# A change to a kernel

A Trainium2 kernel in raw Bass. Each change is traced through the code before it is run; then its result is given, and at the end why.

## The inputs

The reference program's inputs, by name, type and shape:

~~~text
x: float32 [8, 256, 256]
ctx_1024: float32 [8, 120, 256]
L0_ffn_w1_w: float32 [1024, 256]
L0_ffn_w1_s: float32 [1024]
L0_ffn_w2_w: float32 [1024, 256]
L0_ffn_w2_s: float32 [1024]
L0_ffn_h1_w: float32 [1024, 1024]
L0_ffn_h1_s: float32 [1024]
L0_ffn_h2_w: float32 [1024, 1024]
L0_ffn_h2_s: float32 [1024]
L0_ffn_w3_w: float32 [256, 1024]
L0_ffn_w3_s: float32 [256]
~~~

## The kernel

This version passes the check below. Parts that the changes do not touch are left out, as marked.

~~~python
import concourse.bass as bass
from concourse import mybir
from contextlib import ExitStack
NB = 8
TB = 256
D = 256
S = 120
F = 1024
NT = 4
TT = 512
NC = 2
EPS = 1e-5
NP = 7
ORDER = {0: (0, 5, 1, 2, 3, 4, 6), 1: (0, 1, 2, 3, 4, 5, 6)}
FRESH = {0: (0, 1), 1: (0, 1, 5)}
BLOCK = {0: 0, 5: 1, 6: 3}
STORED = {2: 0, 3: 1, 4: 2, 1: 3}
FILLED = {(0, 0): 0, (0, 1): 28, (0, 2): 56, (1, 0): 72, (1, 1): 100, (1, 2): 128, (2, 0): 144}
ENTRIES = {(0, 0): 0, (0, 1): 7, (0, 2): 14, (1, 0): 15, (1, 1): 22, (1, 2): 29}
RING = 8
WRING = 3
TURN = ((4, 5, 6, 7, 0, 1), (6, 7, 0, 1, 4, 5))
TURN0 = (6, 7, 0, 1, 4, 5)
FIRST = (0, 1, 4, 5)
SETS = ((6, 7, 0, 1), (2, 3, 4, 5))
SPIN = (18, 1, 1, 2)
def xattn_ffn(nc, x, ctx_tok, ctx_feat, w12, h1, h2, w3, cols, s3, out):
    f32, f32r, u16, i32 = mybir.dt.float32, mybir.dt.float32r, mybir.dt.uint16, mybir.dt.int32
    bf16 = mybir.dt.bfloat16
    ALU, ACT = mybir.AluOpType, mybir.ActivationFunctionType
    AX = mybir.AxisListType
    ctx = ExitStack()
    with ctx:
        def sb(name, shape, dt, where=ctx):
            return where.enter_context(nc.sbuf_tensor(name, shape, dt))
        def sem(name):
            return ctx.enter_context(nc.semaphore(name))
        ident = sb("ident", [128, 128], f32)
# ... lines 39 to 61 left out
            gX = sb("gX", [128, 2, TB], f32, early)
            gSL = sb("gSL", [128, TB], f32, early)
            gA = sb("gA", [128, 8, TB], f32, early)
            gB = sb("gB", [128, 8, TB], f32, early)
            gy = sb("gy", [128, 2, D], f32, early)
        xs = sb("xs", [128, 16, D], f32)
        H = [sb("H0", [128, 8, 2, TT], f32), sb("H1", [128, 8, 2, TT], f32)]
        TR = sb("TR", [128, RING, 2, TT], f32r)
        WR = [sb(f"WR{i}", [128, 4 * 512], f32r) for i in range(WRING)]
        W12 = sb("W12", [128, 2, 2, 2, 512], f32r)
        X = sb("X", [128, 2, 2, 2, TT], f32r)
        SLY = sb("SLY", [128, 4, TT], f32)
        SL, Y = SLY[:, 0:2, :], SLY[:, 2:4, :]
        ct = sb("ct", [128, 2, 2, D], f32)
        cf = sb("cf", [128, 2, 2, 2, S], f32)
        xn = [sb(f"xn{i}", [128, 2, 2, D], f32) for i in range(2)]
        xt = sb("xt", [128, 2, 2, TB], f32)
        gl = sb("gl", [S, 2, TB], f32)
        hh = sb("hh", [S, 2, TB], f32)
        st = sb("st", [128, 2, 4, 2, 9], f32)
        mv = sb("mv", [128, 2, 4, 2, 2], f32)
        rs = sb("rs", [128, 2, 4, 2], f32)
        wS = {n: nc.dram_tensor(f"blocks_{n}", [len(STORED), 128, 4, 512], bf16, kind="Internal").ap() for n in ("h1", "h2")}
        P = [ctx.enter_context(nc.psum_tensor(f"P{i}", [128, 512], f32)) for i in range(8)]
        s_x0 = [sem("s_in0a"), sem("s_in0b")]
        s_x = [sem(f"s_in{b}") for b in range(NB)]
        s_cf = [sem(f"s_cf{t}") for t in range(NT)]
        s_ct = [sem(f"s_ct{t}") for t in range(NT)]
        e_cf, e_ct = sem("e_cf"), sem("e_ct")
        s_sc, s_s3 = sem("s_sc"), sem("s_s3")
        s_w12 = [sem(f"s_w12{i}") for i in range(2)]
        s_raw = [sem(f"s_raw{i}") for i in range(4)]
        s_comb = sem("s_comb")
        s_S = [sem(f"s_S{i}") for i in range(4)]
        s_w = [sem(f"s_w{i}") for i in range(WRING)]
        s_chk = [sem(f"s_chk{i}") for i in range(4)]
        s_id, s_one, s_mh, s_eps, s_pad = sem("s_id"), sem("s_one"), sem("s_mh"), sem("s_eps"), sem("s_pad")
        s_st = [sem("s_st1"), sem("s_st2")]
        s_mv = [sem("s_mv1"), sem("s_mv2")]
        s_rs = [sem("s_rs1"), sem("s_rs2")]
        s_xn = [sem("s_xn1"), sem("s_xn2")]
        s_tr = [sem("s_tr1"), sem("s_tr2")]
        s_xt, s_gl, s_X0 = sem("s_xt"), sem("s_gl"), sem("s_X0")
        s_s, s_o = sem("s_s"), sem("s_o")
        e_mv, e_rs, e_xn, e_tr, e_xt, e_s = (sem(f"e_{n}") for n in ("mv", "rs", "xn", "tr", "xt", "s"))
        e_gl, e_h, e_o, e_x2, e_X0 = (sem(f"e_{n}") for n in ("gl", "h", "o", "x2", "X0"))
        s_h, s_x2, s_X1 = sem("s_h"), sem("s_x2"), sem("s_X1")
        s_mm1, s_sl, s_g = sem("s_mm1"), sem("s_sl"), sem("s_g")
        s_td, s_hi, s_lo, s_tf, s_pre = sem("s_td"), sem("s_hi"), sem("s_lo"), sem("s_tf"), sem("s_pre")
        s_p, s_sn, s_cd, s_ge = sem("s_p"), sem("s_sn"), sem("s_cd"), sem("s_ge")
        s_m4, s_y, s_y2, s_out = sem("s_m4"), sem("s_y"), sem("s_y2"), sem("s_out")
        s_ab, s_fl, s_fp, s_ft = sem("s_ab"), sem("s_fl"), sem("s_fp"), sem("s_ft")
        g_w, g_in, g_out = sem("g_w"), sem("g_in"), sem("g_out")
        g_st, g_mv, g_ve, g_rs, g_xn, g_tr = (sem(f"g_{n}") for n in ("st", "mv", "ve", "rs", "xn", "tr"))
        g_xt, g_s, g_gl, g_h, g_o, g_x2 = (sem(f"g_{n}") for n in ("xt", "s", "gl", "h", "o", "x2"))
        g_m, g_sl, g_A, g_B, g_C, g_m3, g_y, g_y2 = (sem(f"g_{n}") for n in ("m", "sl", "A", "B", "C", "m3", "y", "y2"))
        x_v = x.rearrange("(b p j) d -> b p j d", j=2, p=128)
        out_v = out.rearrange("(b p j) d -> b p j d", j=2, p=128)
        def side(b):
            return P[2 + b % 2]
        def piece(j):
            return P[(2, 5)[j]]
        def half_done(eng, j, early, n, late):
            if j == 0:
                eng.wait_ge(early, n)
            else:
                eng.wait_ge(late, 1)
        def gate_no(t, m, p=1):
            return 8 * p + m if t == 0 else 8 + 8 * t + m
        def bank1(t, i, p=1):
            return P[(TURN0 if (t, p) == (0, 0) else TURN[t % 2])[i % 6]]
        def tokens1(t, p):
            return slice(p * TB, (p + 1) * TB) if t == 0 else slice(0, TT)
        def nth(L, s):
            return ORDER[L].index(s)
        def fill(c, L, s, kk):
            return FILLED[c, L] + 4 * nth(L, s) + kk
        def fill4(c, half, k):
            return FILLED[c, 2] + 8 * (1 - half) + k
        def source(c, L):
            return H[(c + L) % 2]
        def target(c, L):
            return H[(c + L + 1) % 2]
        def layer_no(c, L):
            return 2 * c + L
        def bank(c, L, s, m):
            if L == 0 and s in (0, 5):
                return P[FIRST[m]]
            return P[SETS[(s + L) % 2][m]]
        def entry(c, L, s):
            return ENTRIES[c, L] + nth(L, s)
        def product_done(eng, c, L, s, m):
            if m < 3:
                eng.wait_ge(s_p, 3 * (7 * layer_no(c, L) + nth(L, s)) + m + 1)
            else:
                eng.wait_ge(s_tf, fill(c, L, s, 3) + 1)
        def consumed(eng, t, i, p=1):
            eng.wait_ge((s_sl, s_g)[i % 2], gate_no(t, i // 2, p) + 1)
        def consumed_last(eng, t, n):
            consumed(eng, t, max(i for i in range(16) if TURN[t % 2][i % 6] == n))
        KEPT = {0: 0, 1: 4, 2: 8}
        ADDED = {(0, 0): 0, (0, 1): 8, (1, 0): 20, (1, 1): 28}
        TOTAL = {(0, 1): 0, (1, 1): 4, (0, 0): 8}
        def kept(eng, c, L, s, m):
            eng.wait_ge(s_sn, 12 * layer_no(c, L) + KEPT[s] + m + 1)
        def added(eng, c, L, blk, m):
            eng.wait_ge(s_cd, ADDED[c, L] + TOTAL[blk] + m + 1)
        def weights_in(eng, r):
            eng.wait_ge(s_w[r % WRING], 16 * (r // WRING + 1))
        GELU = ({(0, 0): 0, (0, 1): 4, (1, 1): 8, (1, 0): 12}, {(0, 1): 0, (1, 1): 4, (0, 0): 8, (1, 0): 12})
        def gelu_done(eng, c, L, k, half):
            eng.wait_ge(s_ge, 16 * (2 * c + L) + GELU[L][k // 4, half] + k % 4 + 1)
        def source_ready(eng, c, L, k, half):
            if L == 0:
                eng.wait_ge(s_g, gate_no(2 * c + half, k) + 1)
            else:
                gelu_done(eng, c, 0, k, half)
        PLAIN = {0: (0, 0), 3: (1, 1), 5: (1, 0)}
        SUMS = {1: ((0, 1), (0, 0), (0, 0), 0), 2: ((1, 1), (0, 0), (0, 0), 4), 6: ((1, 0), (0, 0), (0, 0), 8),
                4: ((1, 1), (0, 1), (0, 1), 12)}
        def tile(buf, block, kk):
            return buf[:, 4 * block[0] + kk, block[1], :]
        PAIRS = ((0, 0), (0, 1), (1, 1), (1, 0))
        def raw(p):
            L, a = PAIRS[p]
            return H[L][:, 4 * a:4 * a + 4, 1, :].bitcast(bf16)
        def raw_left(eng, p):
            eng.wait_ge(s_S[p], 16)
        def operand(c, L, s, kk):
            return tile(source(c, L), PLAIN[s] if s in PLAIN else SUMS[s][2], kk)
        TESTS = 22
        BESIDE = {(0, 0, 2): (0,), (0, 0, 6): (1, 2), (0, 1, 0): (3,), (0, 1, 1): (4,), (0, 1, 2): (5,),
# ... lines 194 to 197 left out
        def beside(c, L, s):
            return BESIDE.get((c, L, s), ())
        def tested(i):
            if i < 9:
                n = 2 + i % 2
            elif i < 13:
                n = 1 - i % 2
            else:
                n = (2, 3, 0, 1)[(i - 13) % 4]
            if n >= 2:
                return (SL, Y)[n - 2].rearrange("p a t -> p (a t)")
            return (xn[0], xt)[n][:, :, :, :].rearrange("p a b d -> p (a b d)")
        def reuse(eng, r):
            c, L = max(at for at, n in ENTRIES.items() if n <= r)
            if L < 2:
                eng.wait_ge(s_tf, FILLED[c, L] + 4 * (r - ENTRIES[c, L]) + 4)
            else:
                eng.wait_ge(s_tf, FILLED[c + 1, 0])
        block = ctx.enter_context(nc.Block())
        @block.sync
        def _(eng):
            def load_x(b):
                eng.dma_start(xs[:, 2 * b:2 * b + 2, :], x_v[b]).then_inc(s_x[b], 16)
            def load_cf(t):
                if t >= 2:
                    eng.wait_ge(s_s, 2 * (t - 1))
                eng.dma_start(cf[:, t % 2, :, :, :], ctx_feat[:, t, :, :, :]).then_inc(s_cf[t], 16)
            def load_ct(t):
                if t >= 2:
                    eng.wait_ge(s_o, 2 * (t - 1))
                eng.dma_start(ct[:, t % 2, :, :], ctx_tok[:, 2 * t:2 * t + 2, :]).then_inc(s_ct[t], 16)
            def sums_out(p):
                eng.wait_ge(s_comb, 4 * (p + 1))
                L, a = PAIRS[p]
                dst = wS[("h1", "h2")[L]][:, :, 2 * a:2 * a + 2, :].rearrange("s p k o -> p s (k o)")
                eng.dma_start(dst, raw(p)).then_inc(s_S[p], 16)
            def load_check(i):
                if i in (0, 1, 13, 14):
                    eng.wait_ge(s_g, gate_no(1 if i < 2 else 3, 7) + 1)
                elif i in (9, 10):
                    eng.wait_ge(s_s, 8)
                elif i < 13:
                    eng.wait_ge(s_fl, i - 1)
                else:
                    eng.wait_ge(s_fl, i - 3)
                if i < 4:
                    eng.dma_start(tested(i), w12[:, i // 2, i % 2, :, :].rearrange("p k o -> p (k o)")).then_inc(s_chk[i % 4], 16)
                elif i < 6:
                    eng.dma_start(tested(i).rearrange("p (k o) -> p k o", k=4), w3[:, 4 * (i - 4):4 * (i - 3), :]).then_inc(s_chk[i % 4], 16)
                else:
                    k, blks = divmod((i - 6) % 8, 2)
                    eng.dma_start(tested(i).rearrange("p (k o) -> p k o", k=2),
                                  (h1, h2)[(i - 6) // 8][:, k, 2 * blks:2 * blks + 2, :]).then_inc(s_chk[i % 4], 16)
            for j in range(2):
                eng.dma_start(xs[:, j, :], x_v[0, :, j, :]).then_inc(s_x0[j], 16)
            eng.dma_start(cf[:, 0, 0, :, :], ctx_feat[:, 0, 0, :, :]).then_inc(e_cf, 16)
            load_x(1)
            eng.dma_start(ct[:, 0, 0, :], ctx_tok[:, 0, :]).then_inc(e_ct, 16)
            eng.dma_start(cf[:, 0, 1, :, :], ctx_feat[:, 0, 1, :, :]).then_inc(s_cf[0], 16)
            eng.dma_start(ct[:, 0, 1, :], ctx_tok[:, 1, :]).then_inc(s_ct[0], 16)
            load_x(2)
            eng.dma_start(sc[:, :], cols).then_inc(s_sc, 16)
            eng.wait_ge(s_w12[0], 16)
            load_x(3)
            eng.wait_ge(s_w12[1], 16)
            load_cf(1)
            load_ct(1)
            load_x(4)
            load_x(5)
            load_cf(2)
            load_ct(2)
            sums_out(0)
            load_x(6)
            load_x(7)
            sums_out(1)
            load_cf(3)
            load_ct(3)
            sums_out(2)
            sums_out(3)
            eng.dma_start(s3b[:, :], s3.broadcast_to([128, D])).then_inc(s_s3, 16)
            for i in range(9):
                load_check(i)
            for q in range(4):
                eng.wait_ge(s_y2, q + 1)
                b = (2, 3, 0, 1)[q]
                eng.dma_start(out_v[b], xs[:, 2 * b:2 * b + 2, :]).then_inc(s_out, 16)
            for i in range(9, TESTS):
                load_check(i)
            for q in range(2):
                eng.wait_ge(s_y2, 4 + q + 1)
                eng.dma_start(out_v[6 + q], xs[:, 12 + 2 * q:14 + 2 * q, :]).then_inc(s_out, 16)
            for j in range(4):
                eng.wait_ge(s_y2, 6 + j + 1)
                eng.dma_start(out_v[4 + j // 2, :, j % 2, :], xs[:, 8 + j, :]).then_inc(s_out, 16)
            eng.wait_ge(s_ft, 1)
            v = eng.value_load(ft[0:1, 0:1].bitcast(i32))
            with eng.If(v != 0):
                eng.wait_ge(s_out, 16 * (NB + 2))
                for v_, n in enumerate(("w1", "w2")):
                    for i in range(2):
                        eng.dma_start(gw[n][:, :, i * 512:(i + 1) * 512], w12[:, i, v_, :, :]).then_inc(g_w, 16)
                for n, w in (("h1", h1), ("h2", h2), ("w3", w3)):
                    eng.dma_start(gw[n][:], w).then_inc(g_w, 16)
                for b in range(NB):
                    if b:
                        eng.wait_ge(g_out, 16 * b)
                    eng.dma_start(gx[:, :, :], x_v[b]).then_inc(g_in, 16)
                    eng.dma_start(gcf[:, :, :], ctx_feat[:, b // 2, b % 2, :, :]).then_inc(g_in, 16)
                    eng.dma_start(gct[:, :], ctx_tok[0:S, b, :]).then_inc(g_in, 16)
                    eng.wait_ge(g_y2, b + 1)
# ... lines 308 to 311 left out
        def _(eng):
            eng.memset(mhalf[:, :], -0.5).then_inc(s_mh, 1)
            eng.memset(ident[:, :], 0.0).then_inc(s_id, 1)
            eng.wait_ge(s_id, 1)
            eng.affine_select(out=ident[:, :], in_=ident[:, :], compare_op=ALU.not_equal, fill=1.0,
                              base=0, pattern=[[-1, 128]], channel_multiplier=1).then_inc(s_id, 1)
            eng.memset(ones[:, :], 1.0).then_inc(s_one, 1)
            eng.wait_ge(s_mh, 1)
            def rstd(norm, b):
                eng.wait_ge(s_mv[norm], b + 1)
                eng.tensor_tensor(rs[:, norm, b % 4, :], mv[:, norm, b % 4, :, 1], mhalf[:, :], ALU.pow).then_inc(s_rs[norm], 1)
            def rstd_half(norm, j):
                half_done(eng, j, e_mv, norm + 1, s_mv[norm])
                eng.tensor_tensor(rs[:, norm, 0, j:j + 1], mv[:, norm, 0, j, 1:2], mhalf[:, 0:1],
                                  ALU.pow).then_inc(e_rs if j == 0 else s_rs[norm], 1)
            def load_w12(i):
                eng.dma_start(W12[:, i, :, :, :], w12[:, i, :, :, :]).then_inc(s_w12[i], 16)
            def place(r):
                return WR[r % WRING][:, :]
            def load_block(r, w, blk):
                if r >= WRING:
                    reuse(eng, r - WRING)
                eng.dma_start(place(r).rearrange("p (k o) -> p k o", k=4), w[:, :, blk, :]).then_inc(s_w[r % WRING], 16)
            def load_w(c, L, s):
                load_block(entry(c, L, s), (h1, h2)[L], BLOCK[s])
            def load_w3(c):
                r = ENTRIES[c, 2]
                reuse(eng, r - WRING)
                eng.dma_start(place(r).rearrange("p (k o) -> p k o", k=8), w3).then_inc(s_w[r % WRING], 16)
            def load_raw(p):
                L, a = PAIRS[p]
                for k in range(2):
                    eng.dma_start(raw(p)[:, :, k * 512:(k + 1) * 512], (h1, h2)[L][:, 2 * a + k, :, :]).then_inc(s_raw[p], 16)
            def load_sum(c, L, s):
                r = entry(c, L, s)
                if r >= WRING:
                    reuse(eng, r - WRING)
                for p in range(4):
                    if PAIRS[p][0] == L:
                        eng.wait_ge(s_S[p], 16)
                eng.dma_start(place(r), wS[("h1", "h2")[L]][STORED[s]].rearrange("p k o -> p (k o)")).then_inc(s_w[r % WRING], 16)
            rstd_half(0, 0)
            rstd_half(0, 1)
            for i in range(2):
                load_w12(i)
            rstd(0, 1)
            eng.wait_ge(s_rs[0], 2)
            eng.tensor_scalar(xn[0][:, 1, 0, :], xs[:, 2, :], mv[:, 0, 1, 0, 0:1], rs[:, 0, 1, 0:1],
                              ALU.subtract, ALU.mult).then_inc(e_xn, 1)
            rstd_half(1, 0)
            rstd_half(1, 1)
            rstd(1, 1)
            load_w(0, 0, 0)
# ... lines 365 to 414 left out
        def _(eng):
            def magnitude(i):
                eng.wait_ge(s_chk[i % 4], 16 * (i // 4 + 1))
                eng.activation(tested(i), tested(i), ACT.Abs).then_inc(s_ab, 1)
            def table(func):
                eng.activation(spare[:, :], mhalf[:, :], func)
            def copy_t(b):
                eng.wait_ge(s_tr[0], b + 1)
                if b >= 2:
                    eng.wait_ge(s_s, b - 1)
                eng.activation(xt[:, b % 2, :, :], side(b)[:, :].rearrange("p (c t) -> p c t", c=2),
                               ACT.Copy).then_inc(s_xt, 1)
            def act_s(b):
                eng.wait_ge(s_s, b + 1)
                if b >= 2:
                    eng.wait_ge(s_h, b - 1)
                eng.activation(gl[:, b % 2, :], side(b)[0:S, 0:TB], ACT.Gelu_apprx_tanh).then_inc(s_gl, 1)
            def first(b):
                t = b // 2
                eng.wait_ge(s_tr[1], b + 1)
                if t >= 2 and b % 2 == 0:
                    eng.wait_ge(s_mm1, 16 * t)
                eng.activation(X[:, t % 2, 0, :, (b % 2) * TB:(b % 2 + 1) * TB],
                               side(b)[:, :].rearrange("p (c t) -> p c t", c=2), ACT.Copy).then_inc(s_X0, 1)
            def copy_half(j):
                half_done(eng, j, e_tr, 1, s_tr[0])
                eng.activation(xt[:, 0, :, j * 128:(j + 1) * 128], piece(j)[:, 0:TB].rearrange("p (c t) -> p c t", c=2),
                               ACT.Copy).then_inc(e_xt if j == 0 else s_xt, 1)
            def act_half(j):
                half_done(eng, j, e_s, 1, s_s)
                eng.activation(gl[:, 0, j * 128:(j + 1) * 128], piece(j)[0:S, 0:128],
                               ACT.Gelu_apprx_tanh).then_inc(e_gl if j == 0 else s_gl, 1)
            def first_half(j):
                half_done(eng, j, e_tr, 2, s_tr[1])
                eng.activation(X[:, 0, 0, :, j * 128:(j + 1) * 128], piece(j)[:, 0:TB].rearrange("p (c t) -> p c t", c=2),
                               ACT.Copy).then_inc(e_X0 if j == 0 else s_X0, 1)
            def silu(t, m, p=1):
                g = gate_no(t, m, p)
                eng.wait_ge(s_mm1, 2 * g + 1)
                if g >= 2:
                    eng.wait_ge(s_g, g - 1)
                if (t, m) == (2, 0):
                    eng.wait_ge(s_fl, 9)
                at = tokens1(t, p)
                eng.activation(SL[:, g % 2, at], bank1(t, 2 * m, p)[:, at], ACT.Silu, scale=sc[:, m:m + 1]).then_inc(s_sl, 1)
            def hi(c, L, s, kk):
                f = fill(c, L, s, kk)
                if s in PLAIN:
                    source_ready(eng, c, L, 4 * PLAIN[s][0] + kk, PLAIN[s][1])
                else:
                    eng.wait_ge(s_td, 16 * layer_no(c, L) + SUMS[s][3] + kk + 1)
                if f >= RING:
                    eng.wait_ge(s_tf, f - RING + 1)
                eng.activation(TR[:, f % RING, 0, :], operand(c, L, s, kk), ACT.Copy).then_inc(s_hi, 1)
            def hi4(c, half, k):
                f = fill4(c, half, k)
                gelu_done(eng, c, 1, k, half)
                eng.wait_ge(s_tf, f - RING + 1)
                eng.activation(TR[:, f % RING, 0, :], target(c, 1)[:, k, half, :], ACT.Copy).then_inc(s_hi, 1)
            def snap(c, L, s, m):
                to = ({0: (1, 0), 1: (1, 1), 2: (0, 1)}, {0: (0, 0), 1: (1, 0), 2: (0, 1)})[L][s]
                product_done(eng, c, L, s, m)
                if (c, L, s) in ((0, 0, 1), (0, 0, 2)):
                    raw_left(eng, s + 1)
                eng.activation(tile(target(c, L), to, m), bank(c, L, s, m)[:, :], ACT.Copy).then_inc(s_sn, 1)
            def put_back(c, m):
                consumed_last(eng, 2 * c + 1, SETS[0][m])
                eng.activation(bank(c, 0, 2, m)[:, :], tile(target(c, 0), (1, 0), m), ACT.Copy).then_inc(s_pre, 1)
# ... lines 483 to 568 left out
                    if t % 2 == 1 and 3 <= m <= 6:
                        hi(t // 2, 0, 1, m - 3)
                    if (t, m) in BESIDE1:
                        magnitude(BESIDE1[t, m])
            table(ACT.Gelu_apprx_tanh)
            copy_half(0)
            copy_half(1)
            act_half(0)
            act_half(1)
            copy_t(1)
            act_s(1)
            first_half(0)
            first_half(1)
            table(ACT.Silu)
            eng.wait_ge(s_sc, 16)
            layer1(0)
            early_products(0)
            layer1(1)
            late_products(0)
# ... lines 588 to 614 left out
            with eng.If(v != 0):
                for b in range(NB):
                    eng.wait_ge(g_tr, 2 * b + 1)
                    eng.activation(gxt[:, :, :], P[0][:, :].rearrange("p (c t) -> p c t", c=2), ACT.Copy).then_inc(g_xt, 1)
                    eng.wait_ge(g_s, b + 1)
                    eng.activation(ggl[:, :], P[1][0:S, 0:TB], ACT.Gelu_apprx_tanh).then_inc(g_gl, 1)
                    eng.wait_ge(g_tr, 2 * b + 2)
                    eng.activation(gX[:, :, :], P[0][:, :].rearrange("p (c t) -> p c t", c=2), ACT.Copy).then_inc(g_xt, 1)
# ... lines 623 to 631 left out
        def _(eng):
            def stats(norm, b):
                spread(norm, b)
                gather(norm, b)
            def spread(norm, b):
                if norm == 0:
                    eng.wait_ge(s_x[b], 16)
                for j in range(2):
                    eng.bn_stats(st[:, norm, b % 4, j, 0:6], xs[:, 2 * b + j, :]).then_inc(s_st[norm], 1)
            def gather(norm, b):
                eng.wait_ge(s_st[norm], 2 * b + 2)
                for j in range(2):
                    last = eng.bn_aggr(mv[:, norm, b % 4, j, :], st[:, norm, b % 4, j, :])
                last.then_inc(s_mv[norm], 1)
            def scale(norm, b):
                if b >= 2:
                    eng.wait_ge(s_tr[norm], b - 1)
                eng.wait_ge(s_mv[norm], b + 1)
                eng.wait_ge(s_rs[norm], b + 1)
                for j in range(1 if (norm, b) == (0, 1) else 0, 2):
                    eng.tensor_scalar(xn[norm][:, b % 2, j, :], xs[:, 2 * b + j, :], mv[:, norm, b % 4, j, 0:1],
                                      rs[:, norm, b % 4, j:j + 1], ALU.subtract, ALU.mult).then_inc(s_xn[norm], 1)
            def stats_half(j):
                eng.wait_ge(s_x0[j], 16)
                eng.bn_stats(st[:, 0, 0, j, 0:6], xs[:, j, :]).then_inc(s_st[0], 1)
                eng.wait_ge(s_st[0], j + 1)
                eng.bn_aggr(mv[:, 0, 0, j, :], st[:, 0, 0, j, :]).then_inc(e_mv if j == 0 else s_mv[0], 1)
            def spread_half(j):
                half_done(eng, j, e_x2, 1, s_x2)
                eng.bn_stats(st[:, 1, 0, j, 0:6], xs[:, j, :]).then_inc(s_st[1], 1)
            def gather_half(j):
                eng.wait_ge(s_st[1], j + 1)
                eng.bn_aggr(mv[:, 1, 0, j, :], st[:, 1, 0, j, :]).then_inc(e_mv if j == 0 else s_mv[1], 1)
            def scale_half(norm, j):
                half_done(eng, j, e_mv, norm + 1, s_mv[norm])
                half_done(eng, j, e_rs, norm + 1, s_rs[norm])
                eng.tensor_scalar(xn[norm][:, 0, j, :], xs[:, j, :], mv[:, norm, 0, j, 0:1], rs[:, norm, 0, j:j + 1],
                                  ALU.subtract, ALU.mult).then_inc(s_xn[norm], 1)
            def gate_half(j):
                half_done(eng, j, e_gl, 1, s_gl)
                at = slice(j * 128, (j + 1) * 128)
                eng.tensor_tensor(hh[:, 0, at], piece(j)[0:S, 0:128], gl[:, 0, at],
                                  ALU.mult).then_inc(e_h if j == 0 else s_h, 1)
            def add_half(j):
                half_done(eng, j, e_o, 1, s_o)
                done = e_x2 if j == 0 else s_x2
                eng.tensor_tensor(xs[:, j, :], piece(j)[:, 0:D], xs[:, j, :], ALU.add).then_inc(done, 1)
            def second_half(j):
                half_done(eng, j, e_X0, 1, s_X0)
                at = slice(j * 128, (j + 1) * 128)
                last = eng.tensor_tensor(X[:, 0, 1, :, at], piece(j)[:, 0:TB].rearrange("p (c t) -> p c t", c=2),
                                         X[:, 0, 0, :, at].bitcast(f32), ALU.subtract)
                if j == 1:
                    last.then_inc(s_X1, 1)
            def gate(b):
                eng.wait_ge(s_gl, b + 1)
                if b >= 2:
                    eng.wait_ge(s_o, b - 1)
                eng.tensor_tensor(hh[:, b % 2, :], side(b)[0:S, 0:TB], gl[:, b % 2, :], ALU.mult).then_inc(s_h, 1)
            def resid(b):
                add_in(b)
                stats(1, b)
            def add_in(b):
                eng.wait_ge(s_o, b + 1)
                r = xs[:, 2 * b:2 * b + 2, :]
                eng.tensor_tensor(r, side(b)[:, :].rearrange("p (j d) -> p j d", j=2), r, ALU.add).then_inc(s_x2, 1)
                eng.wait_ge(s_x2, b + 1)
            def second(b):
                t = b // 2
                eng.wait_ge(s_X0, b + 1)
                at = slice((b % 2) * TB, (b % 2 + 1) * TB)
                eng.tensor_tensor(X[:, t % 2, 1, :, at], side(b)[:, :].rearrange("p (c t) -> p c t", c=2),
                                  X[:, t % 2, 0, :, at].bitcast(f32), ALU.subtract).then_inc(s_X1, 1)
            def both(t, m, p=1):
# ... lines 706 to 711 left out
                eng.scalar_tensor_tensor(out=source(t // 2, 0)[:, m, t % 2, at], in0=bank1(t, 2 * m + 1, p)[:, at],
                                         scalar=sc[:, 8 + m:9 + m], in1=SL[:, g % 2, at],
                                         op0=ALU.mult, op1=ALU.mult).then_inc(s_g, 1)
            def add(c, L, s, kk):
                one, two, to, at = SUMS[s]
# ... lines 717 to 728 left out
                if s == 4:
                    eng.wait_ge(s_td, n + kk + 1)
                eng.tensor_tensor(tile(src, to, kk), tile(src, one, kk), tile(src, two, kk), ALU.subtract).then_inc(s_td, 1)
            def lo(c, L, s, kk):
                f = fill(c, L, s, kk)
                eng.wait_ge(s_hi, f + 1)
                eng.tensor_tensor(TR[:, f % RING, 1, :], operand(c, L, s, kk), TR[:, f % RING, 0, :].bitcast(f32),
                                  ALU.subtract).then_inc(s_lo, 1)
            def lo4(c, half, k):
                f = fill4(c, half, k)
                eng.wait_ge(s_hi, f + 1)
                eng.tensor_tensor(TR[:, f % RING, 1, :], target(c, 1)[:, k, half, :], TR[:, f % RING, 0, :].bitcast(f32),
                                  ALU.subtract).then_inc(s_lo, 1)
            def total(c, L, blk, m):
                to = tile(target(c, L), blk, m)
                s = {(0, 1): 3, (1, 1): 4, (0, 0): 5}[blk]
                other = tile(target(c, L), (1, 0), m) if L == 1 and blk == (1, 1) else to
                product_done(eng, c, L, s, m)
                kept(eng, c, L, {(0, 1): 2, (1, 1): 1, (0, 0): 0}[blk], m)
                eng.tensor_tensor(to, bank(c, L, s, m)[:, :], other, ALU.add).then_inc(s_cd, 1)
            def test(i):
                eng.wait_ge(s_ab, i + 1)
                a = tested(i)
                eng.scalar_tensor_tensor(out=a, in0=a, scalar=1.0, in1=a, op0=ALU.is_ge, op1=ALU.not_equal,
                                         accum_out=fl[:, i:i + 1]).then_inc(s_fl, 1)
            def add_up(c, L, s):
                add(c, L, s, 0)
                add(c, L, s, 1)
                lo(c, L, s, 0)
                add(c, L, s, 2)
                lo(c, L, s, 1)
                add(c, L, s, 3)
                lo(c, L, s, 2)
                lo(c, L, s, 3)
# ... lines 763 to 865 left out
            def final(j):
                eng.wait_ge(s_m4, 3 + j + 1)
                at = slice((j % 2) * D, (j % 2 + 1) * D)
                eng.tensor_tensor(Y[:, j // 2, at], P[(SETS[0] + SETS[1])[2 + j]][:, 0:D], s3b[:, :], ALU.mult).then_inc(s_y, 1)
                eng.wait_ge(s_y, 6 + j + 1)
                eng.tensor_tensor(xs[:, 8 + j, :], Y[:, j // 2, at], xs[:, 8 + j, :], ALU.add).then_inc(s_y2, 1)
# ... lines 872 to 969 left out
            with eng.If(v != 0):
                for b in range(NB):
                    eng.wait_ge(g_in, 48 * (b + 1))
                    for norm in range(2):
# ... lines 974 to 986 left out
                        for j in range(2):
                            eng.tensor_scalar(gxn[:, j, :], gx[:, j, :], gmv[:, j, 0:1], grs[:, j:j + 1],
                                              ALU.subtract, ALU.mult).then_inc(g_xn, 1)
                        if norm == 0:
                            eng.wait_ge(g_gl, b + 1)
                            eng.tensor_tensor(ghh[:, :], P[1][0:S, 0:TB], ggl[:, :], ALU.mult).then_inc(g_h, 1)
                    for m in range(8):
                        eng.wait_ge(g_sl, 8 * b + m + 1)
                        eng.scalar_tensor_tensor(out=gA[:, m, :], in0=P[4][:, 0:TB], scalar=sc[:, 8 + m:9 + m], in1=gSL[:, :],
                                                 op0=ALU.mult, op1=ALU.mult).then_inc(g_A, 1)
                    eng.wait_ge(g_m3, b + 1)
                    for j in range(2):
                        eng.tensor_tensor(gy[:, j, :], P[5][:, j * D:(j + 1) * D], s3b[:, :], ALU.mult).then_inc(g_y, 1)
                    eng.wait_ge(g_y, 2 * b + 2)
                    eng.tensor_tensor(gx[:, :, :], gy[:, :, :], gx[:, :, :], ALU.add).then_inc(g_y2, 1)
        @block.tensor
        def _(eng):
            def turn(norm, b):
                if norm == 0 and b >= 2:
                    eng.wait_ge(s_X1, b - 1)
                if norm == 0 and b in (4, 5):
                    gelu_done(eng, 0, 1, b, 0)
                for j in range(2):
                    if (norm, b, j) == (0, 1, 0):
                        eng.wait_ge(e_xn, 1)
                    else:
                        eng.wait_ge(s_xn[norm], 2 * b + j + (0 if norm == 0 and b >= 1 else 1))
                    for c in range(2):
                        out_ = eng.transpose(side(b)[:, c * TB + j * 128:c * TB + (j + 1) * 128],
                                             xn[norm][:, b % 2, j, c * 128:(c + 1) * 128], ident[:, :])
                out_.then_inc(s_tr[norm], 1)
            def score(b):
                eng.wait_ge(s_cf[b // 2], 16)
                eng.wait_ge(s_xt, b + 1)
                for c in range(2):
                    out_ = eng.matmul(side(b)[0:S, 0:TB], cf[:, (b // 2) % 2, b % 2, c, :], xt[:, b % 2, c, :],
                                      start=(c == 0), stop=(c == 1))
                out_.then_inc(s_s, 1)
            def weigh(b):
                eng.wait_ge(s_ct[b // 2], 16)
                eng.wait_ge(s_h, b + 1)
                for j in range(2):
                    out_ = eng.matmul(side(b)[:, j * D:(j + 1) * D], hh[:, b % 2, j * 128:(j + 1) * 128],
                                      ct[0:S, (b // 2) % 2, b % 2, :], start=True, stop=True)
                out_.then_inc(s_o, 1)
            def first_free(t, i, p=1):
                c = t // 2
                if i >= 6:
                    consumed(eng, t, i - 6, p)
                elif (t, p) == (0, 1):
                    consumed(eng, 0, 10 + i, 0)
                elif t % 2 == 1:
                    if i < 2:
                        consumed(eng, t - 1, 14 + i)
                    else:
                        gelu_done(eng, c, 0, i - 2, 0)
                elif t == 2:
                    if i < 2:
                        gelu_done(eng, 0, 1, 6 + i, 0)
                    else:
                        eng.wait_ge(s_y, i - 1)
            def group(t, i, p=1):
                m, v = divmod(i, 2)
                at = tokens1(t, p)
                for k in range(2):
                    for h in range(2):
                        w = W12[:, m // 4, v, k, (m % 4) * 128:(m % 4 + 1) * 128]
                        out_ = eng.matmul(bank1(t, i, p)[:, at], w, X[:, t % 2, h, k, at],
                                          start=(k == 0 and h == 0), stop=(k == 1 and h == 1))
                return out_
            def bank_free(c, L, s, m):
                if L == 0:
                    if s == 0:
                        consumed_last(eng, 2 * c, FIRST[m])
                    if s == 5:
                        kept(eng, c, 0, 0, m)
# ... lines 1063 to 1109 left out
            def layer4(c, half, k, js=range(4)):
# ... lines 1111 to 1115 left out
                for j in js:
# ... lines 1117 to 1127 left out
                    if k == 7 and (j == 1 or (c, half) == (1, 0)):
                        out_.then_inc(s_m4, 1)
                    elif j == 3:
                        out_.then_inc(s_tf, 1)
            def spin(n):
                for _ in range(n):
                    eng.matmul(P[0][:, 0:256], pad[:, 0:128], pad[:, :], start=True, stop=True)
            def attend(t, i):
                if (t, i) == (0, 2):
                    score(2)
                if (t, i) == (0, 8):
                    turn(0, 3)
                if (t, i) == (0, 14):
                    score(3)
                if t == 2 and i in (6, 8):
                    turn(0, 3 + i // 2)
                if t == 2 and i in (12, 14):
                    score(i // 2)
# ... lines 1146 to 1153 left out
                    weigh(4)
                    weigh(5)
                if (half, k) == (0, 5):
                    turn(1, 4)
                    turn(1, 5)
            def layer1(t):
                if t == 0:
                    eng.wait_ge(s_X1, 1)
                    for i in range(16):
                        if i % 8 == 0:
                            eng.wait_ge(s_w12[i // 8], 16)
                        if i >= 6:
                            consumed(eng, 0, i - 6, 0)
                        group(0, i, 0).then_inc(s_mm1, 1)
                        if i == 9:
                            turn(1, 1)
                        if i == 12:
                            turn(0, 2)
                eng.wait_ge(s_X1, 2 * t + 2)
                for i in range(16):
                    first_free(t, i)
                    group(t, i).then_inc(s_mm1, 1)
                    attend(t, i)
            def turn_half(norm, j):
                eng.wait_ge(s_xn[norm], j + 1)
                for c in range(2):
                    out_ = eng.transpose(piece(j)[:, c * 128:(c + 1) * 128], xn[norm][:, 0, j, c * 128:(c + 1) * 128], ident[:, :])
                out_.then_inc(e_tr if j == 0 else s_tr[norm], 1)
            def score_half(j):
                eng.wait_ge(e_cf, 16)
                half_done(eng, j, e_xt, 1, s_xt)
                for c in range(2):
                    out_ = eng.matmul(piece(j)[0:S, 0:128], cf[:, 0, 0, c, :], xt[:, 0, c, j * 128:(j + 1) * 128],
                                      start=(c == 0), stop=(c == 1))
                out_.then_inc(e_s if j == 0 else s_s, 1)
            def weigh_half(j):
                eng.wait_ge(e_ct, 16)
                half_done(eng, j, e_h, 1, s_h)
                eng.matmul(piece(j)[:, 0:D], hh[:, 0, j * 128:(j + 1) * 128], ct[0:S, 0, 0, :],
                           start=True, stop=True).then_inc(e_o if j == 0 else s_o, 1)
# ... lines 1194 to 1196 left out
            turn_half(0, 0)
            turn_half(0, 1)
            score_half(0)
            score_half(1)
            spin(SPIN[1])
            weigh_half(0)
            spin(SPIN[2])
            weigh_half(1)
            spin(SPIN[3])
            turn(0, 1)
            score(1)
            turn_half(1, 0)
            turn_half(1, 1)
            weigh(1)
            for c in range(NC):
                layer1(2 * c)
                product(c, 0, 0)
                product(c, 0, 5)
                layer1(2 * c + 1)
                for s in ORDER[0][2:]:
# ... lines 1217 to 1228 left out
                                layer4(c, half, k, (j,))
                    else:
                        for k in range(8):
                            layer4(c, half, k)
                            if c == 0:
                                attend4(half, k)
            eng.wait_ge(s_ft, 1)
            v = eng.value_load(ft[0:1, 0:1].bitcast(i32))
            with eng.If(v != 0):
                eng.wait_ge(g_w, 16 * 7)
                for b in range(NB):
                    def turned(norm):
                        for j in range(2):
                            eng.wait_ge(g_xn, 4 * b + 2 * norm + j + 1)
                            for c in range(2):
                                out_ = eng.transpose(P[0][:, c * TB + j * 128:c * TB + (j + 1) * 128],
                                                     gxn[:, j, c * 128:(c + 1) * 128], ident[:, :])
                        out_.then_inc(g_tr, 1)
                    turned(0)
                    eng.wait_ge(g_xt, 2 * b + 1)
                    for c in range(2):
                        out_ = eng.matmul(P[1][0:S, 0:TB], gcf[:, c, :], gxt[:, c, :], start=(c == 0), stop=(c == 1))
                    out_.then_inc(g_s, 1)
                    eng.wait_ge(g_h, b + 1)
                    for j in range(2):
                        out_ = eng.matmul(P[2][:, j * D:(j + 1) * D], ghh[:, j * 128:(j + 1) * 128], gct[:, :], start=True, stop=True)
                    out_.then_inc(g_o, 1)
                    turned(1)
                    eng.wait_ge(g_xt, 2 * b + 2)
                    for m in range(8):
                        if m:
                            eng.wait_ge(g_A, 8 * b + m)
                        for v_, n in enumerate(("w1", "w2")):
                            for k in range(2):
                                out_ = eng.matmul(P[3 + v_][:, 0:TB], gw[n][:, k, m * 128:(m + 1) * 128], gX[:, k, :],
                                                  start=(k == 0), stop=(k == 1))
                        out_.then_inc(g_m, 1)
                    for i, (n, src, ready, done) in enumerate((("h1", gA, g_A, g_B), ("h2", gB, g_B, g_C))):
                        eng.wait_ge(ready, 8 * (b + 1))
                        for m in range(8):
                            if m:
                                eng.wait_ge(done, 8 * b + m)
                            for k in range(8):
                                blk = k // 4 + 2 * (m // 4)
                                out_ = eng.matmul(P[3][:, 0:TB], gw[n][:, k % 4, blk, (m % 4) * 128:(m % 4 + 1) * 128], src[:, k, :],
                                                  start=(k == 0), stop=(k == 7))
                            out_.then_inc(g_m, 1)
                    eng.wait_ge(g_C, 8 * (b + 1))
                    for j in range(2):
                        for k in range(8):
                            out_ = eng.matmul(P[5][:, j * D:(j + 1) * D], gA[:, k, j * 128:(j + 1) * 128], gw["w3"][:, k, :],
                                              start=(k == 0), stop=(k == 7))
                    out_.then_inc(g_m3, 1)
_INS = ["x", "ctx_tok", "ctx_feat", "w12", "h1", "h2", "w3", "cols", "s3"]
def kernel(x, ctx_1024, L0_ffn_w1_w, L0_ffn_w1_s, L0_ffn_w2_w, L0_ffn_w2_s, L0_ffn_h1_w, L0_ffn_h1_s,
# ... lines 1284 to 1286 left out
    from concourse.bass_utils import run_bass_kernel_spmd
    def by_input(w):
        w = np.asarray(w)
        return w.T.reshape(-1, 128, w.shape[0]).transpose(1, 0, 2)
    def by_block(w):
        w = np.asarray(w).T.reshape(2, 4, 128, 2, 512)
        return w.transpose(2, 1, 3, 0, 4).reshape(128, 4, 4, 512)
    c = np.asarray(ctx_1024)
    arrays = {
        "x": np.asarray(x).reshape(NB * TB, D),
        "ctx_tok": np.pad(c.transpose(1, 0, 2), ((0, 128 - S), (0, 0), (0, 0))),
        "ctx_feat": c.reshape(NT, 2, S, 2, 128).transpose(4, 0, 1, 3, 2),
        "w12": np.stack([by_input(w).reshape(128, 2, 2, 512) for w in (L0_ffn_w1_w, L0_ffn_w2_w)], axis=1).transpose(0, 3, 1, 2, 4),
        "h1": by_block(L0_ffn_h1_w), "h2": by_block(L0_ffn_h2_w),
        "w3": by_input(L0_ffn_w3_w),
        "cols": np.concatenate([np.asarray(s).reshape(8, 128).T for s in
                                (L0_ffn_w1_s, L0_ffn_w2_s, L0_ffn_h1_s, L0_ffn_h2_s)], axis=1),
        "s3": np.asarray(L0_ffn_w3_s).reshape(1, D),
    }
    nc = bacc.Bacc("TRN2", target_bir_lowering=False, num_devices=1)
    given, args = {}, []
    for name in _INS:
        a = np.ascontiguousarray(arrays[name])
        given[f"in_{name}"] = a
        args.append(nc.dram_tensor(f"in_{name}", a.shape, mybir.dt.from_np(a.dtype), kind="ExternalInput").ap())
    args.append(nc.dram_tensor("out", (NB * TB, D), mybir.dt.float32, kind="ExternalOutput").ap())
# ... lines 1313 to 1316 left out
~~~

## The check

Each version is built for the chip and then run in the instruction-level simulator with its race detector on. The run must end, and the outputs must be finite and agree with the reference within bounds. A version can fail by a data race, a semaphore race, a deadlock, NaN or inf, wrong values, a read of memory that it has not written, or a refusal by the build. The simulator fills memory that was never written with NaN and refuses most reads of bytes that still belong to an earlier tile.

## Change 1, to the kernel above

~~~diff
--- before.py
+++ after.py
@@ -68,7 +68,7 @@
         H = [sb("H0", [128, 8, 2, TT], f32), sb("H1", [128, 8, 2, TT], f32)]
         TR = sb("TR", [128, RING, 2, TT], f32r)
         WR = [sb(f"WR{i}", [128, 4 * 512], f32r) for i in range(WRING)]
-        W12 = sb("W12", [128, 2, 2, 2, 512], f32r)
+        W12 = sb("W12", [128, 4, 2, 2, 256], f32r)
         X = sb("X", [128, 2, 2, 2, TT], f32r)
         SLY = sb("SLY", [128, 4, TT], f32)
         SL, Y = SLY[:, 0:2, :], SLY[:, 2:4, :]
@@ -89,7 +89,7 @@
         s_ct = [sem(f"s_ct{t}") for t in range(NT)]
         e_cf, e_ct = sem("e_cf"), sem("e_ct")
         s_sc, s_s3 = sem("s_sc"), sem("s_s3")
-        s_w12 = [sem(f"s_w12{i}") for i in range(2)]
+        s_w12 = [sem(f"s_w12{i}") for i in range(3)]
         s_raw = [sem(f"s_raw{i}") for i in range(4)]
         s_comb = sem("s_comb")
         s_S = [sem(f"s_S{i}") for i in range(4)]
@@ -105,6 +105,7 @@
         s_s, s_o = sem("s_s"), sem("s_o")
         e_mv, e_rs, e_xn, e_tr, e_xt, e_s = (sem(f"e_{n}") for n in ("mv", "rs", "xn", "tr", "xt", "s"))
         e_gl, e_h, e_o, e_x2, e_X0 = (sem(f"e_{n}") for n in ("gl", "h", "o", "x2", "X0"))
+        f_tr, f_xt = sem("f_tr"), sem("f_xt")
         s_h, s_x2, s_X1 = sem("s_h"), sem("s_x2"), sem("s_X1")
         s_mm1, s_sl, s_g = sem("s_mm1"), sem("s_sl"), sem("s_g")
         s_td, s_hi, s_lo, s_tf, s_pre = sem("s_td"), sem("s_hi"), sem("s_lo"), sem("s_tf"), sem("s_pre")
@@ -121,6 +122,8 @@
             return P[2 + b % 2]
         def piece(j):
             return P[(2, 5)[j]]
+        def turned_second(c):
+            return P[(3, 4)[c]][:, 0:TB]
         def half_done(eng, j, early, n, late):
             if j == 0:
                 eng.wait_ge(early, n)
@@ -241,7 +244,7 @@
                 else:
                     eng.wait_ge(s_fl, i - 3)
                 if i < 4:
-                    eng.dma_start(tested(i), w12[:, i // 2, i % 2, :, :].rearrange("p k o -> p (k o)")).then_inc(s_chk[i % 4], 16)
+                    eng.dma_start(tested(i), w12[:, i, :, :, :].rearrange("p v k o -> p (v k o)")).then_inc(s_chk[i % 4], 16)
                 elif i < 6:
                     eng.dma_start(tested(i).rearrange("p (k o) -> p k o", k=4), w3[:, 4 * (i - 4):4 * (i - 3), :]).then_inc(s_chk[i % 4], 16)
                 else:
@@ -255,25 +258,24 @@
             eng.dma_start(ct[:, 0, 0, :], ctx_tok[:, 0, :]).then_inc(e_ct, 16)
             eng.dma_start(cf[:, 0, 1, :, :], ctx_feat[:, 0, 1, :, :]).then_inc(s_cf[0], 16)
             eng.dma_start(ct[:, 0, 1, :], ctx_tok[:, 1, :]).then_inc(s_ct[0], 16)
-            load_x(2)
             eng.dma_start(sc[:, :], cols).then_inc(s_sc, 16)
             eng.wait_ge(s_w12[0], 16)
+            load_x(2)
+            eng.wait_ge(s_w12[1], 16)
             load_x(3)
-            eng.wait_ge(s_w12[1], 16)
+            eng.wait_ge(s_w12[2], 16)
             load_cf(1)
             load_ct(1)
             load_x(4)
             load_x(5)
             load_cf(2)
             load_ct(2)
-            sums_out(0)
+            for p in range(4):
+                sums_out(p)
             load_x(6)
             load_x(7)
-            sums_out(1)
             load_cf(3)
             load_ct(3)
-            sums_out(2)
-            sums_out(3)
             eng.dma_start(s3b[:, :], s3.broadcast_to([128, D])).then_inc(s_s3, 16)
             for i in range(9):
                 load_check(i)
@@ -294,8 +296,8 @@
             with eng.If(v != 0):
                 eng.wait_ge(s_out, 16 * (NB + 2))
                 for v_, n in enumerate(("w1", "w2")):
-                    for i in range(2):
-                        eng.dma_start(gw[n][:, :, i * 512:(i + 1) * 512], w12[:, i, v_, :, :]).then_inc(g_w, 16)
+                    for i in range(4):
+                        eng.dma_start(gw[n][:, :, i * 256:(i + 1) * 256], w12[:, i, v_, :, :]).then_inc(g_w, 16)
                 for n, w in (("h1", h1), ("h2", h2), ("w3", w3)):
                     eng.dma_start(gw[n][:], w).then_inc(g_w, 16)
                 for b in range(NB):
@@ -325,7 +327,8 @@
                 eng.tensor_tensor(rs[:, norm, 0, j:j + 1], mv[:, norm, 0, j, 1:2], mhalf[:, 0:1],
                                   ALU.pow).then_inc(e_rs if j == 0 else s_rs[norm], 1)
             def load_w12(i):
-                eng.dma_start(W12[:, i, :, :, :], w12[:, i, :, :, :]).then_inc(s_w12[i], 16)
+                q = slice(i, i + 1) if i < 2 else slice(2, 4)
+                eng.dma_start(W12[:, q, :, :, :], w12[:, q, :, :, :]).then_inc(s_w12[i], 16)
             def place(r):
                 return WR[r % WRING][:, :]
             def load_block(r, w, blk):
@@ -352,7 +355,7 @@
                 eng.dma_start(place(r), wS[("h1", "h2")[L]][STORED[s]].rearrange("p k o -> p (k o)")).then_inc(s_w[r % WRING], 16)
             rstd_half(0, 0)
             rstd_half(0, 1)
-            for i in range(2):
+            for i in range(3):
                 load_w12(i)
             rstd(0, 1)
             eng.wait_ge(s_rs[0], 2)
@@ -424,6 +427,13 @@
                     eng.wait_ge(s_s, b - 1)
                 eng.activation(xt[:, b % 2, :, :], side(b)[:, :].rearrange("p (c t) -> p c t", c=2),
                                ACT.Copy).then_inc(s_xt, 1)
+            def copy_second():
+                for c in range(2):
+                    if c == 0:
+                        eng.wait_ge(f_tr, 1)
+                    else:
+                        eng.wait_ge(s_tr[0], 2)
+                    eng.activation(xt[:, 1, c, :], turned_second(c), ACT.Copy).then_inc(f_xt if c == 0 else s_xt, 1)
             def act_s(b):
                 eng.wait_ge(s_s, b + 1)
                 if b >= 2:
@@ -575,7 +585,7 @@
             copy_half(1)
             act_half(0)
             act_half(1)
-            copy_t(1)
+            copy_second()
             act_s(1)
             first_half(0)
             first_half(1)
@@ -1007,10 +1017,7 @@
                 if norm == 0 and b in (4, 5):
                     gelu_done(eng, 0, 1, b, 0)
                 for j in range(2):
-                    if (norm, b, j) == (0, 1, 0):
-                        eng.wait_ge(e_xn, 1)
-                    else:
-                        eng.wait_ge(s_xn[norm], 2 * b + j + (0 if norm == 0 and b >= 1 else 1))
+                    eng.wait_ge(s_xn[norm], 2 * b + j + (0 if norm == 0 else 1))
                     for c in range(2):
                         out_ = eng.transpose(side(b)[:, c * TB + j * 128:c * TB + (j + 1) * 128],
                                              xn[norm][:, b % 2, j, c * 128:(c + 1) * 128], ident[:, :])
@@ -1050,7 +1057,7 @@
                 at = tokens1(t, p)
                 for k in range(2):
                     for h in range(2):
-                        w = W12[:, m // 4, v, k, (m % 4) * 128:(m % 4 + 1) * 128]
+                        w = W12[:, m // 2, v, k, (m % 2) * 128:(m % 2 + 1) * 128]
                         out_ = eng.matmul(bank1(t, i, p)[:, at], w, X[:, t % 2, h, k, at],
                                           start=(k == 0 and h == 0), stop=(k == 1 and h == 1))
                 return out_
@@ -1160,8 +1167,8 @@
                 if t == 0:
                     eng.wait_ge(s_X1, 1)
                     for i in range(16):
-                        if i % 8 == 0:
-                            eng.wait_ge(s_w12[i // 8], 16)
+                        if i in (0, 4, 8):
+                            eng.wait_ge(s_w12[i // 4], 16)
                         if i >= 6:
                             consumed(eng, 0, i - 6, 0)
                         group(0, i, 0).then_inc(s_mm1, 1)
@@ -1174,6 +1181,23 @@
                     first_free(t, i)
                     group(t, i).then_inc(s_mm1, 1)
                     attend(t, i)
+            def turn_second():
+                eng.wait_ge(e_xn, 1)
+                eng.wait_ge(s_xn[0], 3)
+                for c in range(2):
+                    for j in range(2):
+                        out_ = eng.transpose(turned_second(c)[:, j * 128:(j + 1) * 128],
+                                             xn[0][:, 1, j, c * 128:(c + 1) * 128], ident[:, :])
+                    out_.then_inc(f_tr if c == 0 else s_tr[0], 1)
+            def score_second():
+                eng.wait_ge(s_cf[0], 16)
+                for c in range(2):
+                    if c == 0:
+                        eng.wait_ge(f_xt, 1)
+                    else:
+                        eng.wait_ge(s_xt, 2)
+                    out_ = eng.matmul(side(1)[0:S, 0:TB], cf[:, 0, 1, c, :], xt[:, 1, c, :], start=(c == 0), stop=(c == 1))
+                out_.then_inc(s_s, 1)
             def turn_half(norm, j):
                 eng.wait_ge(s_xn[norm], j + 1)
                 for c in range(2):
@@ -1203,8 +1227,8 @@
             spin(SPIN[2])
             weigh_half(1)
             spin(SPIN[3])
-            turn(0, 1)
-            score(1)
+            turn_second()
+            score_second()
             turn_half(1, 0)
             turn_half(1, 1)
             weigh(1)
@@ -1235,7 +1259,7 @@
             eng.wait_ge(s_ft, 1)
             v = eng.value_load(ft[0:1, 0:1].bitcast(i32))
             with eng.If(v != 0):
-                eng.wait_ge(g_w, 16 * 7)
+                eng.wait_ge(g_w, 16 * 11)
                 for b in range(NB):
                     def turned(norm):
                         for j in range(2):
@@ -1296,7 +1320,7 @@
         "x": np.asarray(x).reshape(NB * TB, D),
         "ctx_tok": np.pad(c.transpose(1, 0, 2), ((0, 128 - S), (0, 0), (0, 0))),
         "ctx_feat": c.reshape(NT, 2, S, 2, 128).transpose(4, 0, 1, 3, 2),
-        "w12": np.stack([by_input(w).reshape(128, 2, 2, 512) for w in (L0_ffn_w1_w, L0_ffn_w2_w)], axis=1).transpose(0, 3, 1, 2, 4),
+        "w12": np.stack([by_input(w).reshape(128, 2, 4, 256) for w in (L0_ffn_w1_w, L0_ffn_w2_w)], axis=1).transpose(0, 3, 1, 2, 4),
         "h1": by_block(L0_ffn_h1_w), "h2": by_block(L0_ffn_h2_w),
         "w3": by_input(L0_ffn_w3_w),
         "cols": np.concatenate([np.asarray(s).reshape(8, 128).T for s in
~~~

### Trace

1. The hunks, in order.
- `W12` becomes `[128, 4, 2, 2, 256]`, the same bytes; `s_w12` gets a third semaphore; `f_tr`, `f_xt` are new.
- `turned_second(c)` is `P[3][:, 0:256]` for c=0 and `P[4][:, 0:256]` for c=1.
- `load_check` i<4 reads `w12[:, i]` whole.
- Sync: `load_x(2)` after `s_w12[0]`, `load_x(3)` after `s_w12[1]`, the rest after `s_w12[2]`; all four `sums_out` move before `load_x(6)`, `load_x(7)`.
- Fallback: four `gw` loads per weight, `g_w` wait 16*11.
- `load_w12` loads quarters 0, 1 and 2:4.
- Scalar: `copy_second` replaces `copy_t(1)`.
- `turn` loses the (0,1,0) case; `group` indexes `m // 2`, `m % 2`; `layer1` waits at i = 0, 4, 8.
- `turn_second`, `score_second` replace `turn(0, 1)`, `score(1)`.
- Host reshape to 4 × 256.

2. Weight layout. `by_input(w)` is [128, 2, 1024]; reshape gives [p, k, 4, 256], stack [p, v, k, q, 256], transpose (0,3,1,2,4) gives [p, q, v, k, 256], matching `W12`. Output column m*128: m=0 is q0, 0:128; m=3 is q1, 128:256, column 384; m=7 is q3, 128:256, column 896. The index is right. `load_check`: `(v k o)` is 2·2·256 = 1024, equal to `tested(i)` of 2·512; four loads cover q = 0..3.

3. Weight waits. Groups i = 0..3 have m = 0, 1 (q0, `s_w12[0]`); i = 4..7 have m = 2, 3 (q1, `s_w12[1]`); i = 8..15 use q2, q3, one DMA on `s_w12[2]`. Each semaphore carries one DMA and is waited at 16. Fallback: 2·4 + 3 = 11 DMAs, 176 = 16*11.

4. `turn`'s count. Remaining norm-0 calls are b = 2..7, where the old offset was already 0. Norm 1 keeps +1. No printed call has (0, 0) or (0, 1). Nothing changes in value.

5. `turn_second` inputs. `xn[0][:, 1, 0]` is written by GpSimd with `e_xn`; `xn[0][:, 1, 1]` by `scale(0, 1)`, the third increment of `s_xn[0]` after two `scale_half`. Both waits, `e_xn` 1 and `s_xn[0]` 3, precede the transposes. `s_tr[0]` becomes 1 at `turn_half(0, 1)` and 2 at c=1 here, as with the old `turn(0, 1)`. `s_xt` is 1 from `copy_half(1)`, 2 from c=1 of `copy_second`. `f_tr` and `f_xt` have one increment each.

6. Layout. The old `side(b)` held c at `c*TB + j*128`; now bank c holds `j*128`, copied to `xt[:, 1, c, :]`. Same content. `xt[:, 1]` has no earlier reader.

7. Is P[3] safe? Sequence: transposes c=0 write P3 columns 0:256, increment `f_tr`; ScalarE reads P3, increments `f_xt`; the c=0 matmul waits `f_xt` and writes `side(1)` = P3 rows 0:120 with start. While ScalarE reads P3, TensorE writes only P4 (c=1 transposes), another bank. The c=1 matmul waits `s_xt` 2; ScalarE's c=1 copy reads P4 while the c=0 matmul writes P3. No bank is shared. Between the two matmuls nothing else writes P3, so the accumulation stands. `act_s(1)` waits `s_s` 2.

8. Is P[4] safe? It has no earlier printed use: `piece` is P2, P5, `spin` is P0. The next TensorE write is `layer1(0)` with `TURN0[4]` = 4 at i=4, after `score_second` waited `s_xt` 2 in the TensorE stream, which the P4 copy's completion raises. That wait closes the write-after-read. Earlier P2 users are untouched. Lines 1194 to 1196 are left out.

9. Deadlock in the head? ScalarE order: `act_half(1)`, `copy_second`, `act_s(1)`, `first_half`. TensorE: `weigh_half(1)`, `turn_second`, `score_second`, `turn_half(1, ·)`. Dependencies mirror the old pair, in two steps. `load_x(2)` now follows `s_w12[0]`; GpSimd issues `load_w12` after `rstd_half(0, 0..1)` only, which need `s_x0` loads issued first. If VectorE waits for `s_x[2]` early, it arrives regardless. No cycle forms.

10. Does moving `sums_out(1..3)` before `load_x(6)`, `load_x(7)` deadlock? They wait `s_comb` 8, 12, 16. Previously `sums_out(2)`, `sums_out(3)` came after `load_cf(3)`, which waits `s_s` 4, and `load_ct(3)`, which waits `s_o` 4. A cycle needs `combine` to follow a wait on `s_x[6]` or `s_x[7]`. `snap` for (0, 0, 1) and (0, 0, 2) waits `raw_left` 2 and 3, inside c=0, layer 0, while `turn(0, 6)`, `turn(0, 7)` are in `attend` at t=2, chunk 1. `combine` is left out; the printed lines show no cycle. Before the block, `load_cf(2)` waits `s_s` 2 and `load_ct(2)` waits `s_o` 2, as before.

11. What did the old order give `load_x(6)`, `load_x(7)`? They write `xs[:, 12:16]`, never written before, and now come later, behind more waits. `xs` is allocated after the `early` tensors close; those belong to the fallback, whose accesses come after `s_ft`. `load_cf(3)` and `load_ct(3)` keep their own waits. `sums_out(p)` keeps `s_comb` 4(p+1), and each has its own `s_S[p]`. Issuing `sums_out(2)`, `sums_out(3)` without the preceding `s_s` 4 and `s_o` 4 waits affects only reads of `raw(p)` and writes of `wS`, which those counts do not guard. Conversely, later Sync instructions still follow every wait they followed before.

12. Did `turn(0, 1)` carry an order now lost? Its waits were `e_xn` 1 and `s_xn[0]` 3, both kept; `score(1)` waited `s_cf[0]` 16 and `s_xt` 2, both kept. `copy_t(1)` waited `s_tr[0]` 2, kept at c=1. The c=0 copy waits only `f_tr`, attached to the last c=0 transpose; the Trainium skill, page "TensorE: Matmul & The Clock Gate", states matmuls finish in program order, so both j are covered. `scale(0, 3)` waits `s_tr[0]` 2 before overwriting `xn[0][:, 1]`; that increment sits on the last transpose of `turn_second`. Two consecutive ScalarE copies write disjoint halves of `xt`.

13. Legality and resources. Transposes write fp32 128×128 into one bank; copies read PSUM on ScalarE; the `W12` cast stays on the GpSimd queue. Three semaphores are added; the printed declarations sum to about 115, under the chip's 256. The slice `w12[:, 2:4]` is contiguous per partition, 2048 elements.

14. Weighing. No printed line yields a fault. The riskiest new access is the c=0 matmul overwriting P3 after ScalarE's read, closed by `eng.wait_ge(f_xt, 1)`; next is P4's reuse, closed by `eng.wait_ge(s_xt, 2)`. The residual risk is a deadlock through the unprinted `combine` order with `sums_out` ahead of `load_x(6)`. The forecast is a pass.

Verdict before the run: it passes the check (chance of passing: 82 in 100).

### Result

The version passed the check.

## Why change 1 passed

A near version failed with a data race:

~~~text
PsumBankConflict: PSUM bank conflict (core 0): Activation READ(P3) and the earlier PE WRITE(P3) both use PSUM bank 3, partitions 0-31, and nothing orders them: the earlier instruction is PE instruction #36 and engine Activation is only synchronized with PE instructions through #34.
Prior Instruction I-3337 :  PE Matmult out=[dt.float32@P3_set+384:[[512, 128], [1, 128]]] in=[dt.float32@ident_set:[[128, 128], [1, 128]], dt.float32@xn0_set+896:[[1024, 128], [1, 128]]] start_tensor_calc=True stop_tensor_calc=True is_transpose=True tile_size=(128, 128) tile_position=(0, 0)  update:S[s_tr1]++1
[cut]
~~~

From that version to this one (the hunks that bear on the fault; 2 others are left out):

~~~diff
--- before.py
+++ after.py
@@ -123,6 +123,6 @@
         def piece(j):
             return P[(2, 5)[j]]
-        def scores_second():
-            return P[4][0:S, 0:TB]
+        def turned_second(c):
+            return P[(3, 4)[c]][:, 0:TB]
         def half_done(eng, j, early, n, late):
             if j == 0:
@@ -434,11 +434,10 @@
                     else:
                         eng.wait_ge(s_tr[0], 2)
-                    eng.activation(xt[:, 1, c, :], side(1)[:, c * TB:(c + 1) * TB], ACT.Copy).then_inc(f_xt if c == 0 else s_xt, 1)
+                    eng.activation(xt[:, 1, c, :], turned_second(c), ACT.Copy).then_inc(f_xt if c == 0 else s_xt, 1)
             def act_s(b):
                 eng.wait_ge(s_s, b + 1)
                 if b >= 2:
                     eng.wait_ge(s_h, b - 1)
-                src = scores_second() if b == 1 else side(b)[0:S, 0:TB]
-                eng.activation(gl[:, b % 2, :], src, ACT.Gelu_apprx_tanh).then_inc(s_gl, 1)
+                eng.activation(gl[:, b % 2, :], side(b)[0:S, 0:TB], ACT.Gelu_apprx_tanh).then_inc(s_gl, 1)
             def first(b):
                 t = b // 2
@@ -1189,5 +1187,5 @@
                 for c in range(2):
                     for j in range(2):
-                        out_ = eng.transpose(side(1)[:, c * TB + j * 128:c * TB + (j + 1) * 128],
+                        out_ = eng.transpose(turned_second(c)[:, j * 128:(j + 1) * 128],
                                              xn[0][:, 1, j, c * 128:(c + 1) * 128], ident[:, :])
                     out_.then_inc(f_tr if c == 0 else s_tr[0], 1)
~~~

The riskiest place is the split of block 1's turn into two steps: ScalarE's c=0 copy starts on `f_tr`, while TensorE still runs the two c=1 transposes. The line `return P[(3, 4)[c]][:, 0:TB]` keeps this right: c=0 goes to P3 and c=1 to P4, so the early read and the running writes are in different banks.

The near version wrote both halves into `side(1)`, that is P3. Its message names a PE write at `P3_set+384`, which is c*TB + j*128 = 256 + 128 for c=1, j=1, the last transpose. The Activation read is likely the c=0 copy, synchronized only "through #34", two instructions before #36. The columns were disjoint (0:256 read, 256:512 written). The rule, from the Trainium skill, page "PSUM — Partial Sum Buffer", is that two engines on one bank and quadrant collide even at different addresses; the message agrees. The original kernel also wrote both halves into `side(1)`, but `copy_t(1)` waited on `s_tr[0]` 2, after all four transposes.

In this version the score matmul's reuse of P3 is ordered by `eng.wait_ge(f_xt, 1)`, and P4's later reuse follows `eng.wait_ge(s_xt, 2)`. The chip was not run.

The trace in hindsight. The forecast was right. Step 7 decided it: "While ScalarE reads P3, TensorE writes only P4", the very overlap the near version lost. Step 14 ranked the `f_xt` wait as riskiest rather than this bank split. Step 13's "sum to about 115" is a little low: the printed declarations give 117 before and 120 with the three added, still under 256. Step 8 rested on left-out TensorE lines for earlier P4 use, step 10 on the unprinted `combine`, step 11 partly on left-out fallback tensors. The run ending settles step 10's deadlock doubt over `sums_out` before `load_x(6)`, in the simulator.

To carry over. When a PSUM producer is split so that a reader starts after the first part, check which bank TensorE writes while that read runs: disjoint columns of the same bank and quadrant still collide, so the later part needs another bank or quadrant, or one of the reader and the later part must wait for the other.
